# A change to a kernel

A Trainium2 kernel in raw Bass. Each change is traced through the code before it is run; then its result is given, and at the end why.

## The inputs

From the reference program:

~~~python
kernel_name = 'mk_lm_tower_d1_tok_ids1024_r4_c66f20'
~~~

The reference program's inputs, by name, type and shape:

~~~text
x: int32 [8, 512]
L0_tok_weight: float32 [8000, 256]
L0_attn_W_qkv: float32 [768, 256]
L0_attn_W_o: float32 [256, 256]
L0_ffn_gate_w: float32 [8, 256]
L0_ffn_expert_w: float32 [8, 256, 256]
~~~

## The kernel

This version passes the check below. Parts that the changes do not touch are left out, as marked.

~~~python
from contextlib import ExitStack
import numpy as np
import concourse.bass as bass
from concourse import mybir
F32 = mybir.dt.float32
BF16 = mybir.dt.bfloat16
I32 = mybir.dt.int32
U32 = mybir.dt.uint32
ALU = mybir.AluOpType
ACT = mybir.ActivationFunctionType
AX = mybir.AxisListType
P = 128
HEADS = 16
HEAD_DIM = 16
PAIRS = HEAD_DIM // 2
EPS = 1e-5
ROPE_THETA = 10000.0
NEG = -1e30
GROUP = 4
TERMS = [(0, 0), (0, 1), (0, 2), (1, 0), (1, 1), (2, 0)]
TROWS = len(TERMS) * HEAD_DIM
MROWS = 3
class Seq:
    def __init__(self, c, q=None):
        self.c, self.q = c, q
        self.index = c if q is None else 2 * q + c
        self.parity = c % 2
    def plus(self, n):
        return Seq(self.c + n, self.q)
class Signal:
    def __init__(self, sem, per, primed=0):
        self.sem, self.per, self.primed = sem, per, primed
    def due(self, s, n):
        return s.q is not None or s.c * self.per + n > 0
    def at(self, s, n):
        value = s.c * self.per + n + self.primed
        assert value > 0, "nothing to wait for, or prime it"
        return value if s.q is None else s.index * self.per + (n + self.primed)
def tower(nc, x, weight, w_qk, w_v, w_o, w_gate, w_exp, rope, ident, identb, mask, tables, out):
    B, S, _ = out.shape
    DEPTH, D = weight.shape
    C = D // P
    T = S // P
    E = w_gate.shape[2]
    G = HEADS // GROUP
    CAP = P + B * S
    W = 2 * D + 4
    NT = B * S // P + E
    NA = ((B - 1) * S // P - (E - 1)) // 4 * 4
    RT = 8
    RA = -(-NA // RT)
    assert NT % RT == 0 and RA < NT // RT and B % 2 == 0 and S == 512
    U1, U2 = [], []
    for i in range(T):
        n = min(GROUP, 512 // ((i + 1) * P))
        U1 += [(i, h, n) for h in range(0, GROUP, n)]
    for j in range(T):
        n = min(GROUP, 512 // ((T - j) * P))
        U2 += [(j, h, n) for h in range(0, GROUP, n)]
    N1, N2 = len(U1), len(U2)
    A1, A2 = N1 * G, N2 * G
    RING = 8
    assert N1 == N2 == 11
    LEAD = N1 + 7
    S1B, S2B, PVB, MB = 0, 3, 5, 6
    YB = (2, 3)
    with ExitStack() as ctx:
        def sb(name, shape, dt=F32):
            return ctx.enter_context(nc.sbuf_tensor(name, shape, dt))
        def signal(name, per, primed=0):
            return Signal(ctx.enter_context(nc.semaphore(name)), per, primed)
# ... lines 72 to 81 left out
        before = sb("before", [P, 2, P], BF16)
# ... lines 83 to 96 left out
        parts = sb("parts", [P, 3, 2, 2, S], BF16)
        qs = [sb(f"qs{p}", [TROWS + MROWS, HEADS, S], BF16) for p in range(2)]
        ks = [sb(f"ks{p}", [TROWS + MROWS, HEADS, S], BF16) for p in range(2)]
        VN = T * HEADS * 2 * HEAD_DIM
        vbuf = sb("vbuf", [P, max(2 * VN, RT * W)])
        vaug = [vbuf[:, p * VN:(p + 1) * VN].rearrange("p (i h d) -> p i h d", i=T, h=HEADS)
                for p in range(2)]
        negm = sb("negm", [P, 2, T, GROUP])
        mrest = sb("mrest", [P, 2, T, GROUP])
        mparts = sb("mparts", [P, 2, T, MROWS, GROUP], BF16)
        mrow = sb("mrow", [MROWS * GROUP, 2, S], BF16)
        probs = sb("probs", [P, RING, 512])
        oT = sb("oT", [P, 2, S])
        rden = sb("rden", [P, 2, T * GROUP])
        attn = sb("attn", [P, T, D])
        res = [sb(f"res{p}", [P, T, D]) for p in range(2)]
# ... lines 113 to 129 left out
        ps = ctx.enter_context(nc.psum_tensor("ps", [P, 8, 512], F32))
        NORM_STEPS = 2 * T + 2 + 3 * 3
# ... lines 132 to 159 left out
        mt_ps = signal("maxT_in_psum", G)
        mt_rdy = signal("maxT_ready", G)
        m_in = [signal(f"max_rows_in{p}", 16 * G // 2) for p in range(2)]
        s2_ps = signal("scoresT_in_psum", A2)
        exped = signal("exp_done", A2)
# ... lines 165 to 198 left out
        N_TA, N_TB = 17, 16
        N_INIT = 2
        routed_rows = nc.dram_tensor("routed_rows", (E * CAP + P, W), F32, kind="Internal").ap()
        out_rows = out.rearrange("b s d -> (b s) d")
        def schedule(engine, before_first, body, after_last):
            before_first(Seq(-1))
            body(Seq(0), True, False)
            with engine.Fori(0, B // 2 - 1) as q:
                body(Seq(1, q), False, False)
                body(Seq(2, q), False, False)
            body(Seq(B - 1), False, True)
            after_last(Seq(B - 1))
        def p_unit(k, u):
            j, _, n = u
            w = (T - j) * P
            return probs[:, k % RING, 0:n * w].rearrange("p (h w) -> p h w", w=w)
        def value(sig, rd, n):
            c, r = rd
            base_value = c * sig.per + n + sig.primed
            return base_value if r is None else r * sig.per + base_value
        def stack(engine, f, part, t):
            part_rdy = (high, middle, low)[part]
            engine.wait_ge(part_rdy.sem, part_rdy.at(f, t + 1))
            dst = (qs, ks)[t][f.parity]
            for n, term in enumerate(TERMS):
                if term[t] == part:
                    for eo in range(2):
                        r = 2 * n + eo
                        engine.dma_start(dst[r:TROWS:TROWS // PAIRS, :, :], parts[:, part, t, eo, :])\
                            .then_inc(stacked.sem, 16)
        def tile_no(rd, u):
            return rd[0] * RT + u if rd[1] is None else rd[1] * RT + (rd[0] * RT + u)
        def later_tiles(engine, tile):
            for n in range(NA, RA * RT):
                tile((n // RT, None), n % RT)
            with engine.Fori(0, NT // RT - RA) as r:
                for u in range(RT):
                    tile((RA, r), u)
        def misc(m):
            return MB + m % 2
        @block.sync
        def _(sp):
            sp.dma_start(ids_all[:, 0:B, :], x).then_inc(ids_in.sem, 16)
            for dst, src in ((idf, ident), (wqk, w_qk), (trig, rope), (wv, w_v)):
                sp.dma_start(dst[:], src).then_inc(consts.sem, 16)
            for dst, src in ((idb, identb), (causal, mask[0]), (rank, mask[1]),
                             (before, tables[0]), (cnt, tables[1]), (tok, tables[2]), (tab, tables[3]), (wg, w_gate)):
                sp.dma_start(dst[:], src).then_inc(consts2.sem, 16)
            for p in range(2):
                sp.dma_start(ks[p][TROWS:TROWS + MROWS, :, :], tables[4]).then_inc(consts2.sem, 16)
            def max_rows(s, g):
                sp.wait_ge(mt_rdy.sem, mt_rdy.at(s, g + 1))
                sp.dma_start(qs[s.parity][TROWS:TROWS + MROWS, g * GROUP:(g + 1) * GROUP, :],
                             mrow[:, g % 2, :]).then_inc(m_in[g % 2].sem, 16)
            def keep_residual(f, s):
                if h2_rdy.due(s, 0):
                    sp.wait_ge(h2_rdy.sem, h2_rdy.at(s, 0))
                sp.wait_ge(rows_in.sem, rows_in.at(f, 16 * T))
                sp.dma_start(res[f.parity][:, :, :], emb[f.parity][:, :, :]).then_inc(res_in.sem, 16)
            def start(s):
                f = s.plus(1)
                keep_residual(f, s)
                sp.dma_start(wo[:], w_o).then_inc(consts2.sem, 16)
                for part in range(3):
                    stack(sp, f, part, 0)
                max_rows(f, 0)
                sp.dma_start(we[:], w_exp).then_inc(experts_in.sem, 16)
            def pads(a, b):
                for e in range(a, b):
                    sp.dma_start(routed_rows[e * CAP:e * CAP + P, :].rearrange("p (a w) -> p a w", a=4),
                                 pad[:, :].unsqueeze(1).to_broadcast([P, 4, W // 4])).then_inc(padded.sem, 16)
            def body(s, first, last):
                f, b = s.plus(1), s.plus(-1)
                max_rows(s, 1)
                if last:
                    sp.wait_ge(pad_set.sem, 1)
                    pads(0, E // 2)
                if not last:
                    if s2_ps.due(s, 0):
                        sp.wait_ge(s2_ps.sem, s2_ps.at(s, 0))
                    stack(sp, f, 0, 0)
                    stack(sp, f, 1, 0)
                max_rows(s, 2)
                if last:
                    pads(E // 2, E + 1)
                if not last:
                    stack(sp, f, 0, 1)
                    stack(sp, f, 2, 0)
                    stack(sp, f, 1, 1)
                    stack(sp, f, 2, 1)
                    keep_residual(f, s)
                max_rows(s, 3)
                if not last:
                    max_rows(f, 0)
                if not first:
                    sp.wait_ge(routed.sem, routed.at(b, 16 * T))
                    sp.sem_inc(xr_free.sem, 1)
            schedule(sp, start, body, lambda s: None)
            def load(rd, u):
                row = sp.value_load(tiles[0:1, 0, bass.ds(tile_no(rd, u), 1)], min_val=0, max_val=E * CAP)
                if rd != (0, None):
                    sp.wait_ge(y_out[u].sem, value(y_out[u], rd, 0))
                sp.dma_start(xin[:, u, :], routed_rows[bass.ds(row, P), :]).then_inc(tile_in[u].sem, 16)
            sp.wait_ge(ta_step.sem, N_TA)
            sp.wait_ge(pv_done.sem, (B - 1) * pv_done.per)
            for n in range(NA):
                if n == VN // W:
                    sp.wait_ge(pv_done.sem, B * pv_done.per)
                load((n // RT, None), n % RT)
            sp.wait_ge(routed.sem, B * routed.per)
            sp.wait_ge(padded.sem, 16 * (E + 1))
            sp.wait_ge(tb_step.sem, N_TB)
# ... lines 311 to 314 left out
        def _(pool):
# ... lines 316 to 321 left out
            def gather_start(n):
                if rows_in.due(n, 0):
                    pool.wait_ge(rows_in.sem, rows_in.at(n, 0))
                pool.sem_inc(waited.sem, 1)
                nc.gpsimd.tensor_copy(ids[:, :], ids_all[:, n.c, :] if n.q is None else
                                      ids_all[:, bass.ds(n.index, 1), :].rearrange("p a i -> p (a i)"))\
                    .then_inc(ids_cp.sem, 1)
                nc.gpsimd.memset(emb[n.parity][:, :, :], 0.0).then_inc(emb_zero.sem, 1)
                pool.wait_ge(ids_cp.sem, ids_cp.at(n, 1))
                pool.wait_ge(emb_zero.sem, emb_zero.at(n, 1))
                pool.sem_inc(waited.sem, 1)
            def gather(n, i):
                nc.gpsimd.indirect_dma_start(
                    out=emb[n.parity][:, i, :], out_offset=None, in_=weight,
                    in_offset=bass.IndirectOffsetOnAxis(ap=ids[:, i:i + 1].bitcast(U32), axis=0),
                    bounds_check=DEPTH - 1, oob_is_err=False).then_inc(rows_in.sem, 16)
            def rope_sum(f, t, eo):
                pool.wait_ge(turned.sem, turned.at(f, 4 * t + eo + 3))
                if t == 0:
                    if low.due(f, 0):
                        pool.wait_ge(low.sem, low.at(f, 0))
                nc.gpsimd.tensor_tensor(qk[:, t, eo, :], turn[:, 2 * eo, :], turn[:, 2 * eo + 1, :],
                                        ALU.add if eo else ALU.subtract).then_inc(roped.sem, 1)
            def rest(f, t):
                pool.wait_ge(high.sem, high.at(f, t + 1))
                nc.gpsimd.tensor_tensor(qk[:, t, :, :], qk[:, t, :, :], parts[:, 0, t, :, :],
                                        ALU.subtract).then_inc(less.sem, 1)
            def low_part(f, t):
                pool.wait_ge(middle.sem, middle.at(f, t + 1))
                nc.gpsimd.tensor_tensor(parts[:, 2, t, :, :], qk[:, t, :, :], parts[:, 1, t, :, :],
                                        ALU.subtract).then_inc(low.sem, 1)
            def mask_unit(s, g, k):
                n = g * N2 + k
                pool.wait_ge(exped.sem, exped.at(s, n + 1))
                pool.sem_inc(waited.sem, 1)
                v = p_unit(n, U2[k])[:, :, 0:P]
                nc.gpsimd.affine_select(out=v, in_=v, compare_op=ALU.is_ge, fill=zero, base=0,
                                        pattern=[[0, U2[k][2]], [1, P]],
                                        channel_multiplier=-1).then_inc(masked.sem, 1)
            def base_tile(k, i):
                pool.wait_ge(xn2_rdy.sem, xn2_rdy.at(k, i + 1))
                nc.gpsimd.tensor_tensor(xr[:, i, D:2 * D], h2[:, i, :], xn2[:, i, :],
                                        ALU.add).then_inc(base.sem, 1)
            def route(k, i):
                if i == 0:
                    pool.wait_ge(p_rdy.sem, p_rdy.at(k, 1))
                    pool.wait_ge(base.sem, base.at(k, T))
                    pool.sem_inc(waited.sem, 1)
                nc.gpsimd.indirect_dma_start(
                    out=routed_rows, in_=xr[:, i, :], in_offset=None,
                    out_offset=bass.IndirectOffsetOnAxis(ap=pos[:, 1, i:i + 1].bitcast(U32), axis=0),
                    bounds_check=E * CAP - 1, oob_is_err=False).then_inc(routed.sem, 16)
            def start(s):
                f, n = s.plus(1), s.plus(2)
                for m in (f, n):
                    gather_start(m)
                    for i in range(T):
                        gather(m, i)
            def body(s, first, last):
                f, b, n = s.plus(1), s.plus(-1), s.plus(2)
                for t in range(A2):
                    mask_unit(s, t // N2, t % N2)
                    if not last:
                        if t == 0:
                            pool.wait_ge(res_in.sem, res_in.at(s, 16))
                            gather_start(n)
                        if 1 <= t < 1 + T:
                            gather(n, t - 1)
                        if t in (6, 7):
                            rope_sum(f, 0, t - 6)
                        if t == 9:
                            rest(f, 0)
                        if t in (13, 14):
                            rope_sum(f, 1, t - 13)
                        if t == 15:
                            low_part(f, 0)
                        if t == 17:
                            rest(f, 1)
                        if t == 21:
                            low_part(f, 1)
                    if not first:
                        if 33 <= t < 33 + T:
                            base_tile(b, t - 33)
                        if t in (41, 42) and not last:
                            route(b, t - 41)
                        if t == 43:
                            for i in range(0 if last else 2, T):
                                route(b, i)
            def scatter(rd, u):
                pool.wait_ge(y_rdy.sem, value(y_rdy, rd, u + 1))
                pool.sem_inc(waited.sem, 1)
                nc.gpsimd.indirect_dma_start(
                    out=out_rows, in_=y[:, u, :], in_offset=None,
                    out_offset=bass.IndirectOffsetOnAxis(ap=xin[:, u, 2 * D:2 * D + 1].bitcast(U32), axis=0),
                    bounds_check=B * S - 1, oob_is_err=False).then_inc(y_out[u].sem, 16)
            def scatters(a, b):
                for n in range(a, b):
                    scatter((n // RT, None), n % RT)
            def end(s):
                scatters(0, 5)
                for i in range(T):
                    base_tile(s, i)
                scatters(5, 8)
                for i in range(T):
                    route(s, i)
                scatters(8, NA)
# ... lines 428 to 430 left out
        def _(act):
            def copy(dst, src, done):
                nc.scalar.activation(dst, src, ACT.Copy).then_inc(done.sem, 1)
            def xT(n, c):
                act.wait_ge(xt_ps.sem, xt_ps.at(n, c + 1))
                if v_ps.due(n, 0):
                    act.wait_ge(v_ps.sem, v_ps.at(n, 0))
                copy(xnT[:, c, :], ps[:, misc(23 + 2 * c), :], xt_rdy)
            def v_half(s, k):
                f = s.plus(1)
                act.wait_ge(v_ps.sem, v_ps.at(f, k + 1))
                if pv_done.due(s, 0):
                    act.wait_ge(pv_done.sem, pv_done.at(s, 0))
                copy(vaug[f.parity][:, 2 * k:2 * k + 2, :, 0:HEAD_DIM],
                     ps[:, misc(12 + 3 * k), :].rearrange("p (i h d) -> p i h d", i=2, d=HEAD_DIM), v_rdy)
            def high_part(f, t):
                act.wait_ge(roped.sem, roped.at(f, 2 * t + 2))
                if stacked.due(f, 0):
                    act.wait_ge(stacked.sem, stacked.at(f, 0))
                copy(parts[:, 0, t, :, :], qk[:, t, :, :], high)
            def middle_part(f, t):
                act.wait_ge(less.sem, less.at(f, t + 1))
                copy(parts[:, 1, t, :, :], qk[:, t, :, :], middle)
            def max_row(s, g, bank):
                act.wait_ge(mt_ps.sem, mt_ps.at(s, g + 1))
                used = m_in[g % 2]
                if used.due(s, 16 * (g // 2)):
                    act.wait_ge(used.sem, used.at(s, 16 * (g // 2)))
                copy(mrow[:, g % 2, :], ps[0:MROWS * GROUP, bank, 0:S // 2].bitcast(BF16), mt_rdy)
            def exp_unit(s, g, k):
                n = g * N2 + k
                j, _, nh = U2[k]
                w = nh * (T - j) * P
                act.wait_ge(s2_ps.sem, s2_ps.at(s, n + 1))
                last_use = n - RING + 1 if n >= RING else n + (A2 - 1 - n) // RING * RING + 1 - A2
                if pv_done.due(s, last_use):
                    act.wait_ge(pv_done.sem, pv_done.at(s, last_use))
                nc.scalar.activation(probs[:, n % RING, 0:w], ps[:, S2B + n % 2, 0:w], ACT.Exp,
                                     scale=HEAD_DIM ** -0.5).then_inc(exped.sem, 1)
            def out_T(s, g):
                act.wait_ge(pv_done.sem, pv_done.at(s, (g + 1) * N2))
                if o_ps.due(s, g - 1):
                    act.wait_ge(o_ps.sem, o_ps.at(s, g - 1))
                copy(oT[:, g % 2, :], ps[:, PVB, :], ot_rdy)
            def attn_T(s, c):
                k = s.plus(-1)
                act.wait_ge(aT_ps.sem, aT_ps.at(k, c + 1))
                if g_ps.due(k, 0):
                    act.wait_ge(g_ps.sem, g_ps.at(k, 0))
                copy(bT[:, c, :], ps[:, misc(6 + c), :], aT_rdy)
            def x2_T(s, c):
                k = s.plus(-1)
                act.wait_ge(x2_ps.sem, x2_ps.at(k, c + 1))
                act.wait_ge(wo_ps.sem, wo_ps.at(k, 2))
                copy(bT[:, c, :], ps[:, misc(16 + c), :], x2_rdy)
            def start(s):
                f, n = s.plus(1), s.plus(2)
                xT(f, 0)
                xT(f, 1)
                act.wait_ge(s_init.sem, N_INIT)
                for t in range(2):
                    high_part(f, t)
                for t in range(2):
                    middle_part(f, t)
                for part in range(3):
                    stack(act, f, part, 1)
                v_half(s, 0)
                v_half(s, 1)
                max_row(f, 0, misc(19))
                xT(n, 0)
                xT(n, 1)
            def body(s, first, last):
                f, n = s.plus(1), s.plus(2)
                for t in range(A2):
                    g, k = t // N2, t % N2
                    exp_unit(s, g, k)
                    if k == 3 and not (first and g == 0):
                        out_T(s if g else s.plus(-1), (g - 1) % G)
                    if k == 5 and g < G - 1:
                        max_row(s, g + 1, misc((2, 8, 13)[g]))
                    if not last:
                        if t == 9:
                            high_part(f, 0)
                        if t == 12:
                            middle_part(f, 0)
                        if t == 16:
                            high_part(f, 1)
                        if t == 20:
                            middle_part(f, 1)
                        if t in (26, 31):
                            v_half(s, t // 31)
                        if t == 38:
                            max_row(f, 0, misc(19))
                        if t in (42, 43):
                            xT(n, t - 42)
                    if not first:
                        if t in (13, 15):
                            attn_T(s, t // 15)
                        if t in (34, 35):
                            x2_T(s, t - 34)
            def tile_T(rd, u):
                act.wait_ge(xi_ps.sem, value(xi_ps, rd, u + 1))
                act.wait_ge(y_ps.sem, value(y_ps, rd, u - 1))
                copy(xinT[:, u % 2, :, :].rearrange("p c n -> p (c n)"), ps[:, u % 2, 0:D], xi_rdy)
            def tiles_T(a, b):
                for n in range(a, b):
                    tile_T((n // RT, None), n % RT)
            def end(s):
                e = s.plus(1)
                out_T(s, G - 1)
                attn_T(e, 0)
                attn_T(e, 1)
                tiles_T(0, 6)
                x2_T(e, 0)
                x2_T(e, 1)
                tiles_T(6, NA)
            schedule(act, start, body, end)
            later_tiles(act, tile_T)
        @block.vector
        def _(dve):
# ... lines 551 to 553 left out
            for sig in (n_step[1], r_step, h2_rdy, y_rdy):
                dve.sem_inc(sig.sem, sig.primed)
            def norm(which, s, src, dst, ready, piece):
                step, st, agg, v = n_step[which], stats[:, which], mv[:, which], nv[:, which]
                done = [0, 1, 2, 3, 4, 8, 9, 10, 13, 16, 19][piece]
                def link(ins):
                    ins.then_inc(step.sem, 1)
                if piece < T:
                    link(nc.vector.bn_stats(st[:, piece, :], src[:, piece, :]))
                elif piece == 4:
                    dve.wait_ge(step.sem, step.at(s, done))
                    dve.sem_inc(waited.sem, 1)
                    for i in range(T):
                        link(nc.vector.bn_aggr(agg[:, i, :], st[:, i, :]))
                elif piece == 5:
                    dve.wait_ge(step.sem, step.at(s, done))
                    link(nc.vector.tensor_scalar(v[:, 0, :], agg[:, :, 1], EPS, None, ALU.add))
                elif piece == 6:
                    dve.wait_ge(step.sem, step.at(s, done))
                    link(nc.vector.tensor_scalar(v[:, 2, :].bitcast(I32), v[:, 0, :].bitcast(I32), -0.5,
                                                 float(0x5F3759DF), ALU.mult, ALU.add))
                elif piece < 10:
                    dve.wait_ge(step.sem, step.at(s, done))
                    link(nc.vector.tensor_tensor(v[:, 1, :], v[:, 2, :], v[:, 2, :], ALU.mult))
# ... lines 578 to 583 left out
                else:
                    assert done == step.per
                    dve.wait_ge(step.sem, step.at(s, done))
                    for i in range(T):
                        nc.vector.tensor_scalar(dst[:, i, :], src[:, i, :], agg[:, i, 0:1], v[:, 2, i:i + 1],
                                                ALU.subtract, ALU.mult).then_inc(ready.sem, 1)
            def front_norm(f, piece):
                if piece == 0:
                    dve.wait_ge(rows_in.sem, rows_in.at(f, 16 * T))
                if piece == 10:
                    if xt_ps.due(f, 0):
                        dve.wait_ge(xt_ps.sem, xt_ps.at(f, 0))
                norm(0, f, emb[f.parity], xn, xn_rdy, piece)
            def back_norm(k, piece):
                if piece < T:
                    dve.wait_ge(h2_rdy.sem, h2_rdy.at(k, piece // 2 + 1))
                if piece == 10:
                    if xr_free.due(k, 0):
                        dve.wait_ge(xr_free.sem, xr_free.at(k, 0))
                norm(1, k, h2, xn2, xn2_rdy, piece)
            def products(f, t, x_):
                dve.wait_ge(qk_ps.sem, qk_ps.at(f, 2 * t + x_ + 1))
                if roped.due(f, 2 * t):
                    dve.wait_ge(roped.sem, roped.at(f, 2 * t))
                for eo in range(2):
                    nc.vector.tensor_tensor(turn[:, 2 * eo + x_, :], ps[:, misc(4 * t + x_), :],
                                            trig[:, (eo + x_) % 2, :], ALU.mult).then_inc(turned.sem, 1)
            def maximum(s, g, k):
                i, h0, n = U1[k]
                at = g * N1 + k
                dve.wait_ge(s1_ps.sem, s1_ps.at(s, at + 1))
                nc.vector.tensor_reduce(
                    negm[:, g % 2, i, h0:h0 + n],
                    ps[:, S1B + at % 3, 0:n * (i + 1) * P].rearrange("p (h w) -> p h w", h=n),
                    AX.X, ALU.max, negate=True).then_inc(s1_max.sem, 1)
            def split_max(s, g):
                dve.wait_ge(s1_max.sem, s1_max.at(s, (g + 1) * N1))
                if mt_ps.due(s, g - 1):
                    dve.wait_ge(mt_ps.sem, mt_ps.at(s, g - 1))
                m, r, q = negm[:, g % 2, :, :], mrest[:, g % 2, :, :], mparts[:, g % 2, :, :, :]
                nc.vector.tensor_copy(q[:, :, 0, :], m).then_inc(m_step.sem, 1)
                dve.wait_ge(m_step.sem, m_step.at(s, 3 * g + 1))
                nc.vector.tensor_tensor(r, m, q[:, :, 0, :], ALU.subtract).then_inc(m_step.sem, 1)
                dve.wait_ge(m_step.sem, m_step.at(s, 3 * g + 2))
                nc.vector.tensor_copy(q[:, :, 1, :], r).then_inc(m_step.sem, 1)
                dve.wait_ge(m_step.sem, m_step.at(s, 3 * g + 3))
                nc.vector.tensor_tensor(q[:, :, 2, :], r, q[:, :, 1, :], ALU.subtract).then_inc(m_rdy.sem, 1)
            def divide(s, g, bank):
# ... lines 632 to 636 left out
                if g == 0:
                    if aT_ps.due(s, 0):
                        dve.wait_ge(aT_ps.sem, aT_ps.at(s, 0))
                w = GROUP * HEAD_DIM
                nc.vector.tensor_tensor(
                    attn[:, :, g * w:(g + 1) * w].rearrange("p i (h d) -> p i h d", d=HEAD_DIM),
                    ps[:, bank, :].rearrange("p (i h d) -> p i h d", i=T, d=2 * HEAD_DIM)[:, :, :, 0:HEAD_DIM],
                    r.rearrange("p (i h a) -> p i h a", i=T, a=1).to_broadcast([P, T, GROUP, HEAD_DIM]),
                    ALU.mult).then_inc(at_rdy.sem, 1)
            def residual(s, half):
                k = s.plus(-1)
                dve.wait_ge(wo_ps.sem, wo_ps.at(k, half + 1))
                dve.wait_ge(res_in.sem, res_in.at(k, 16))
                if base.due(k, 0):
                    dve.wait_ge(base.sem, base.at(k, 0))
                nc.vector.tensor_tensor(h2[:, 2 * half:2 * half + 2, :], res[k.parity][:, 2 * half:2 * half + 2, :],
                                        ps[:, misc(10 + half), :].rearrange("p (i d) -> p i d", i=2),
                                        ALU.add).then_inc(h2_rdy.sem, 1)
            def over(v):
                return v.unsqueeze(2).to_broadcast([P, T, E])
# ... lines 657 to 694 left out
            def ahead(s, t):
                n = t + LEAD
                return (s if n < A1 else s.plus(1)), n // N1 % G, n % N1
            def start(s):
                f, n = s.plus(1), s.plus(2)
                for piece in range(11):
                    front_norm(f, piece)
                dve.wait_ge(consts.sem, 16 * N_CONST)
                for t in range(2):
# ... lines 704 to 717 left out
                dve.wait_ge(consts2.sem, 16 * N_CONST2)
                for piece in range(11):
                    front_norm(n, piece)
                for t in range(A1 - LEAD, A1):
                    maximum(*ahead(s, t))
                    if t == A1 - LEAD + N1 - 1:
                        split_max(f, 0)
            def body(s, first, last):
                f, b, n = s.plus(1), s.plus(-1), s.plus(2)
                for t in range(A1):
                    if not last or t + LEAD < A1:
                        maximum(*ahead(s, t))
                    if t % N1 == 3 and not (last and t // N1 == G - 1):
                        split_max(*ahead(s, t)[0:2])
                    if not last:
                        if t in (1, 4):
                            products(f, 0, t // 4)
                        if t in (9, 12):
                            products(f, 1, t // 12)
                        for piece in {16: (0,), 17: (1,), 18: (2, 3), 20: (4, 5), 22: (6, 7), 23: (8,),
                                      33: (9,), 34: (10,)}.get(t, ()):
                            front_norm(n, piece)
                    if not first:
                        if t == 7:
                            divide(b, G - 1, misc(3))
                        if t in (20, 23):
                            residual(s, t // 23)
                        for piece in {21: (0,), 22: (1,), 24: (2, 3), 26: (4, 5), 27: (6, 7), 28: (8,), 30: (9,),
                                      31: (10,)}.get(t, ()):
                            back_norm(b, piece)
                        if t == 37:
                            choose(s)
                        if t == 39:
                            positions(s)
                    if t in (18, 29, 40):
                        divide(s, t // N1 - 1, misc((9, 14, 21)[t // N1 - 1]))
            k = [0]
            def cut(at, n):
                return tab[:, at:at + n]
# ... lines 757 to 765 left out
            def step(sig, ins):
                ins.then_inc(sig.sem, 1)
                k[0] += 1
                dve.wait_ge(sig.sem, k[0])
            def tile_counts(sig, limits, op):
                step(sig, nc.vector.tensor_tensor(counts, cnt[0:1, :], starts, ALU.subtract))
                f = tw[:, 0, 0:E * 32].rearrange("p (e k) -> p e k", k=32)
                step(sig, nc.vector.tensor_tensor(f, counts.unsqueeze(2).to_broadcast([1, E, 32]),
                                                  limits.unsqueeze(1).to_broadcast([1, E, 32]), op))
                step(sig, nc.vector.tensor_reduce(per, f, AX.X, ALU.add))
            def tile_ends(sig):
                t = tw[:, 1, 0:E * E].rearrange("p (e f) -> p e f", f=E)
                step(sig, nc.vector.tensor_tensor(t, below, per.unsqueeze(1).to_broadcast([1, E, E]), ALU.mult))
                step(sig, nc.vector.tensor_reduce(ends, t, AX.X, ALU.add))
            def tile_experts(sig, n):
                o = tw[:, 2, 0:n * E].rearrange("p (j e) -> p j e", e=E)
                step(sig, nc.vector.tensor_tensor(o, ends.unsqueeze(1).to_broadcast([1, n, E]),
                                                  number[:, 0:n].unsqueeze(2).to_broadcast([1, n, E]), ALU.is_le))
                step(sig, nc.vector.tensor_reduce(expert[:, 0:n], o, AX.X, ALU.add))
            def tile_hops(sig, n):
                o = tw[:, 2, 0:n * E].rearrange("p (j e) -> p j e", e=E)
                w = tw[:, 3, 0:n * E].rearrange("p (j e) -> p j e", e=E)
                step(sig, nc.vector.tensor_tensor(w, o, hop.unsqueeze(1).to_broadcast([1, n, E]), ALU.mult))
                step(sig, nc.vector.tensor_reduce(row[:, 0:n], w, AX.X, ALU.add))
# ... lines 790 to 805 left out
            def later_tile_counts():
                sig = tb_step
                tile_counts(sig, fills, ALU.is_gt)
                step(sig, nc.vector.tensor_tensor(per, per, done[:, :], ALU.subtract))
                tile_ends(sig)
# ... lines 811 to 824 left out
            def tile_sum(rd, u):
                dve.wait_ge(y_ps.sem, value(y_ps, rd, u + 1))
                nc.vector.tensor_tensor(y[:, u, :], ps[:, YB[u % 2], 0:D], xin[:, u, D:2 * D],
                                        ALU.add).then_inc(y_rdy.sem, 1)
            def tile_sums(a, b):
                for n in range(a, b):
                    tile_sum((n // RT, None), n % RT)
            def end(s):
# ... lines 833 to 836 left out
                residual(e, 1)
                for piece in range(11):
                    back_norm(s, piece)
                    if 5 <= piece < 10:
                        tile_sums(piece - 5, piece - 4)
                tile_sums(5, 6)
                choose(e)
# ... lines 844 to 852 left out
        def _(pe):
# ... lines 854 to 856 left out
            def turn_rows(src, bank, c, done):
                for i in range(T):
                    mm = pe.transpose(ps[:, bank, i * P:(i + 1) * P], src[:, i, c * P:(c + 1) * P], idf[:, :])
                mm.then_inc(done.sem, 1)
            def turn_xn(n, c):
                pe.wait_ge(xn_rdy.sem, xn_rdy.at(n, T))
                turn_rows(xn, misc(23 + 2 * c), c, xt_ps)
            def project_qk(f, n, c):
                mm = pe.matmul(ps[:, misc((0, 1, 4, 5)[n]), :], wqk[:, c, n, :], xnT[:, c, :],
                               start=(c == 0), stop=(c == C - 1))
                if c == C - 1:
                    mm.then_inc(qk_ps.sem, 1)
            def tokens_by(src, w, bank, tile, done):
                for c in range(C):
                    mm = pe.matmul(ps[:, bank, tile % 2 * D:(tile % 2 + 1) * D], src[:, c, tile * P:(tile + 1) * P],
                                   w[:, c, :], start=(c == 0), stop=(c == C - 1))
                if tile % 2:
                    mm.then_inc(done.sem, 1)
            def turn_max(s, g, bank):
                pe.wait_ge(m_rdy.sem, m_rdy.at(s, g + 1))
                view = ps[0:MROWS * GROUP, bank, 0:S // 2].bitcast(BF16)
                for i in range(T):
                    mm = pe.transpose(view[:, i * P:(i + 1) * P],
                                      mparts[:, g % 2, i, :, :].rearrange("p a h -> p (a h)"), idb[:, :])
                mm.then_inc(mt_ps.sem, 1)
            def turn_out(s, g, bank):
                pe.wait_ge(ot_rdy.sem, ot_rdy.at(s, g + 1))
                for i in range(T):
                    mm = pe.transpose(ps[:, bank, i * P:(i + 1) * P], oT[:, g % 2, i * P:(i + 1) * P], idf[:, :])
                mm.then_inc(o_ps.sem, 1)
            def pass1_unit(s, g, k):
# ... lines 888 to 894 left out
                if s1_max.due(s, read):
                    pe.wait_ge(s1_max.sem, s1_max.at(s, read))
                q, kk = qs[s.parity], ks[s.parity]
                for x_ in range(n):
                    hd = g * GROUP + h0 + x_
                    pe.matmul(ps[:, bank, x_ * w:(x_ + 1) * w], q[0:TROWS, hd, i * P:(i + 1) * P],
                              kk[0:TROWS, hd, 0:w], start=True, stop=False)
                    mm = pe.matmul(ps[:, bank, (x_ + 1) * w - P:(x_ + 1) * w], idb[:, :],
                                   causal[:, :], start=False, stop=True)
                mm.then_inc(s1_ps.sem, 1)
            def pass2_unit(s, g, k):
# ... lines 906 to 908 left out
                if k == 0:
                    pe.wait_ge(m_in[g % 2].sem, m_in[g % 2].at(s, 16 * (g // 2 + 1)))
                if exped.due(s, at - 1):
                    pe.wait_ge(exped.sem, exped.at(s, at - 1))
                for x_ in range(n):
                    hd = g * GROUP + h0 + x_
                    mm = pe.matmul(ps[:, S2B + at % 2, x_ * w:(x_ + 1) * w],
                                   ks[s.parity][:, hd, j * P:(j + 1) * P], qs[s.parity][:, hd, j * P:S],
                                   start=True, stop=True)
                mm.then_inc(s2_ps.sem, 1)
            def pv(s, g, j):
# ... lines 920 to 925 left out
                for k in units:
                    _, h0, nh = U2[k]
                    pr = p_unit(g * N2 + k, U2[k])
                    for x_ in range(nh):
                        hh = h0 + x_
                        mm = pe.matmul(ps[32 * hh:32 * hh + 32, PVB, j * P:S],
                                       vaug[s.parity][:, j, g * GROUP + hh, :], pr[:, x_, :],
                                       start=(j == 0), stop=(j == T - 1))
                    mm.then_inc(pv_done.sem, 1)
            def gates(s):
                k = s.plus(-1)
                pe.wait_ge(x2_rdy.sem, x2_rdy.at(k, C))
                for i in range(T):
                    for c in range(C):
                        mm = pe.matmul(ps[:, misc(18), i * E:(i + 1) * E], bT[:, c, i * P:(i + 1) * P],
                                       wg[:, c, :], start=(c == 0), stop=(c == C - 1))
                mm.then_inc(g_ps.sem, 1)
            def ranks(s):
                pe.wait_ge(g_step.sem, g_step.at(s.plus(-1), g_step.per))
                for i in range(T + 1):
                    for j in range(min(i + 1, T)):
                        mm = pe.matmul(ps[:, misc(18), (T + i) * E:(T + i + 1) * E],
                                       before[:, 0 if i == j else 1, :], onehot[:, j, :],
                                       start=(j == 0), stop=(j == min(i, T - 1)))
                mm.then_inc(r_ps.sem, 1)
            def ahead(s, t):
                n = t + LEAD
                return (s if n < A1 else s.plus(1)), n // N1 % G, n % N1
            def start(s):
# ... lines 955 to 977 left out
                for t in range(A1 - LEAD, A1):
                    pass1_unit(*ahead(s, t))
                    if t == A1 - 5:
                        pe.wait_ge(v_rdy.sem, v_rdy.at(f, 2))
                        turn_max(f, 0, misc(19))
                pe.wait_ge(mt_rdy.sem, mt_rdy.at(f, 1))
                turn_xn(n, 0)
                pe.wait_ge(xt_rdy.sem, xt_rdy.at(n, 1))
                turn_xn(n, 1)
            def body(s, first, last):
                f, b, n = s.plus(1), s.plus(-1), s.plus(2)
                for t in range(A2):
# ... lines 990 to 1023 left out
                    if t in (8, 9) and not last:
                        pe.wait_ge(mt_rdy.sem, mt_rdy.at(s, 2))
                        project_qk(f, 2, t - 8)
                    if t in (11, 12) and not last:
# ... lines 1028 to 1032 left out
                    if t == 13 and not first:
# ... lines 1034 to 1036 left out
                        else:
                            pe.wait_ge(mt_rdy.sem, mt_rdy.at(s, 2))
                        turn_rows(attn, misc(6), 0, aT_ps)
                    if t == 15 and not first:
# ... lines 1041 to 1055 left out
                    if t in (19, 20) and not first:
                        pe.wait_ge(aT_rdy.sem, aT_rdy.at(b, C))
                        pe.wait_ge(mt_rdy.sem, mt_rdy.at(s, 3))
                        tokens_by(bT, wo, misc(10), t - 19, wo_ps)
                    if t in (22, 23) and not first:
                        pe.wait_ge(at_rdy.sem, at_rdy.at(s, 1))
                        tokens_by(bT, wo, misc(11), t - 20, wo_ps)
                    if t in (25, 26) and not last:
                        if first:
                            pe.wait_ge(mt_rdy.sem, mt_rdy.at(s, 3))
                        else:
                            pe.wait_ge(h2_rdy.sem, h2_rdy.at(b, 1))
# ... lines 1068 to 1080 left out
                    if t in (30, 31) and not last:
                        pe.wait_ge(mt_rdy.sem, mt_rdy.at(s, 4))
                        tokens_by(xnT, wv, misc(15), t - 28, v_ps)
                    if t == 34 and not first:
# ... lines 1085 to 1087 left out
                    if t == 35 and not first:
                        if last:
                            pe.wait_ge(mt_rdy.sem, mt_rdy.at(s, 4))
                        else:
                            pe.wait_ge(v_rdy.sem, v_rdy.at(f, 2))
# ... lines 1093 to 1103 left out
                    if t == 40:
                        if not last:
                            pe.wait_ge(mt_rdy.sem, mt_rdy.at(f, 1))
                        else:
                            pe.wait_ge(x2_rdy.sem, x2_rdy.at(b, 2))
# ... lines 1109 to 1115 left out
            def turn_tile(rd, u):
                pe.wait_ge(tile_in[u].sem, value(tile_in[u], rd, 16))
                for c in range(C):
                    mm = pe.transpose(ps[:, u % 2, c * P:(c + 1) * P], xin[:, u, c * P:(c + 1) * P], idf[:, :])
                mm.then_inc(xi_ps.sem, 1)
            def expert_tile(rd, u):
                e = pe.value_load(tiles[0:1, 1, bass.ds(tile_no(rd, u), 1)], min_val=0, max_val=E - 1)
                pe.wait_ge(xi_rdy.sem, value(xi_rdy, rd, u + 1))
                pe.wait_ge(y_rdy.sem, value(y_rdy, rd, u - 1))
                for c in range(C):
                    mm = pe.matmul(ps[:, YB[u % 2], 0:D], xinT[:, u % 2, c, :],
                                   we[:, c, bass.ds(e, 1), :].rearrange("p a d -> p (a d)"),
                                   start=(c == 0), stop=(c == C - 1))
                mm.then_inc(y_ps.sem, 1)
            def expert_tiles(a, b):
                for n in range(a, b):
                    if n + 1 < NA:
                        turn_tile(((n + 1) // RT, None), (n + 1) % RT)
                    expert_tile((n // RT, None), n % RT)
# ... lines 1135 to 1161 left out
            def later_tile(rd, u):
                if u == 0 or (rd, u) == ((NA // RT, None), NA % RT):
                    turn_tile(rd, u)
                if u + 1 < RT:
                    turn_tile(rd, u + 1)
                expert_tile(rd, u)
            later_tiles(pe, later_tile)
def kernel(x, L0_tok_weight, L0_attn_W_qkv, L0_attn_W_o, L0_ffn_gate_w, L0_ffn_expert_w):
# ... lines 1170 to 1172 left out
    D = L0_tok_weight.shape[1]
    B, S = x.shape
    E = L0_ffn_gate_w.shape[0]
    C = D // P
    def chunks(w_t):
        return np.ascontiguousarray(w_t.reshape(C, P, -1).transpose(1, 0, 2))
# ... lines 1179 to 1191 left out
    before = np.stack([np.triu(np.ones((P, P)), 1), np.ones((P, P))], axis=1).astype(ml_dtypes.bfloat16)
    cnt = np.tile(np.arange(E, dtype=np.float32) * cap + P, (P, 1))
# ... lines 1194 to 1197 left out
    rank = np.tile(np.arange(E, 0, -1, dtype=np.float32), (P, 1))
# ... lines 1199 to 1208 left out
    t = {n: nc.dram_tensor(f"in_{n}", a.shape, mybir.dt.from_np(a.dtype), kind="ExternalInput").ap()
         for n, a in arrays.items()}
    out = nc.dram_tensor("out", (B, S, D), F32, kind="ExternalOutput").ap()
# ... lines 1212 to 1216 left out
~~~

## The check

Each version is built for the chip and then run in the instruction-level simulator with its race detector on. The run must end, and the outputs must be finite and agree with the reference within bounds. A version can fail by a data race, a semaphore race, a deadlock, NaN or inf, wrong values, a read of memory that it has not written, or a refusal by the build. The simulator fills memory that was never written with NaN and refuses most reads of bytes that still belong to an earlier tile.

## Change 1, to the kernel above

~~~diff
--- before.py
+++ after.py
@@ -246,10 +246,6 @@
                 sp.dma_start(dst[:], src).then_inc(consts2.sem, 16)
             for p in range(2):
                 sp.dma_start(ks[p][TROWS:TROWS + MROWS, :, :], tables[4]).then_inc(consts2.sem, 16)
-            def max_rows(s, g):
-                sp.wait_ge(mt_rdy.sem, mt_rdy.at(s, g + 1))
-                sp.dma_start(qs[s.parity][TROWS:TROWS + MROWS, g * GROUP:(g + 1) * GROUP, :],
-                             mrow[:, g % 2, :]).then_inc(m_in[g % 2].sem, 16)
             def keep_residual(f, s):
                 if h2_rdy.due(s, 0):
                     sp.wait_ge(h2_rdy.sem, h2_rdy.at(s, 0))
@@ -261,7 +257,6 @@
                 sp.dma_start(wo[:], w_o).then_inc(consts2.sem, 16)
                 for part in range(3):
                     stack(sp, f, part, 0)
-                max_rows(f, 0)
                 sp.dma_start(we[:], w_exp).then_inc(experts_in.sem, 16)
             def pads(a, b):
                 for e in range(a, b):
@@ -269,27 +264,19 @@
                                  pad[:, :].unsqueeze(1).to_broadcast([P, 4, W // 4])).then_inc(padded.sem, 16)
             def body(s, first, last):
                 f, b = s.plus(1), s.plus(-1)
-                max_rows(s, 1)
                 if last:
                     sp.wait_ge(pad_set.sem, 1)
-                    pads(0, E // 2)
+                    pads(0, E + 1)
                 if not last:
                     if s2_ps.due(s, 0):
                         sp.wait_ge(s2_ps.sem, s2_ps.at(s, 0))
                     stack(sp, f, 0, 0)
                     stack(sp, f, 1, 0)
-                max_rows(s, 2)
-                if last:
-                    pads(E // 2, E + 1)
-                if not last:
+                    stack(sp, f, 2, 0)
                     stack(sp, f, 0, 1)
-                    stack(sp, f, 2, 0)
                     stack(sp, f, 1, 1)
                     stack(sp, f, 2, 1)
                     keep_residual(f, s)
-                max_rows(s, 3)
-                if not last:
-                    max_rows(f, 0)
                 if not first:
                     sp.wait_ge(routed.sem, routed.at(b, 16 * T))
                     sp.sem_inc(xr_free.sem, 1)
@@ -384,9 +371,10 @@
                     if not last:
                         if t == 0:
                             pool.wait_ge(res_in.sem, res_in.at(s, 16))
+                        if t == 22:
                             gather_start(n)
-                        if 1 <= t < 1 + T:
-                            gather(n, t - 1)
+                        if 23 <= t < 23 + T:
+                            gather(n, t - 23)
                         if t in (6, 7):
                             rope_sum(f, 0, t - 6)
                         if t == 9:
@@ -457,6 +445,10 @@
                 if used.due(s, 16 * (g // 2)):
                     act.wait_ge(used.sem, used.at(s, 16 * (g // 2)))
                 copy(mrow[:, g % 2, :], ps[0:MROWS * GROUP, bank, 0:S // 2].bitcast(BF16), mt_rdy)
+            def max_rows(s, g):
+                act.wait_ge(mt_rdy.sem, mt_rdy.at(s, g + 1))
+                act.dma_start(qs[s.parity][TROWS:TROWS + MROWS, g * GROUP:(g + 1) * GROUP, :],
+                              mrow[:, g % 2, :]).then_inc(m_in[g % 2].sem, 16)
             def exp_unit(s, g, k):
                 n = g * N2 + k
                 j, _, nh = U2[k]
@@ -497,6 +489,7 @@
                 v_half(s, 0)
                 v_half(s, 1)
                 max_row(f, 0, misc(19))
+                max_rows(f, 0)
                 xT(n, 0)
                 xT(n, 1)
             def body(s, first, last):
@@ -508,6 +501,8 @@
                         out_T(s if g else s.plus(-1), (g - 1) % G)
                     if k == 5 and g < G - 1:
                         max_row(s, g + 1, misc((2, 8, 13)[g]))
+                    if k == 6 and g < G - 1:
+                        max_rows(s, g + 1)
                     if not last:
                         if t == 9:
                             high_part(f, 0)
@@ -521,6 +516,8 @@
                             v_half(s, t // 31)
                         if t == 38:
                             max_row(f, 0, misc(19))
+                        if t == 39:
+                            max_rows(f, 0)
                         if t in (42, 43):
                             xT(n, t - 42)
                     if not first:
@@ -734,8 +731,8 @@
                             products(f, 0, t // 4)
                         if t in (9, 12):
                             products(f, 1, t // 12)
-                        for piece in {16: (0,), 17: (1,), 18: (2, 3), 20: (4, 5), 22: (6, 7), 23: (8,),
-                                      33: (9,), 34: (10,)}.get(t, ()):
+                        for piece in {33: (0,), 34: (1,), 35: (2, 3), 36: (4, 5), 37: (6, 7), 38: (8,),
+                                      39: (9,), 40: (10,)}.get(t, ()):
                             front_norm(n, piece)
                     if not first:
                         if t == 7:
~~~

### Trace

1. The diff in order.
   - SP: `max_rows` goes away (semaphores `mt_rdy`, `m_in`; destination `qs` rows 96..98; source `mrow`), in start and body.
   - SP last body: both pad ranges become `pads(0, E + 1)`.
   - SP body: `stack(sp, f, 2, 0)` now precedes `stack(sp, f, 0, 1)` (`parts`, `qs`, `ks`, `stacked`).
   - Pool: `gather_start(n)` moves from t=0 to 22 and the gathers from 1..4 to 23..26 (`ids`, `emb`, `rows_in`). The `res_in` wait stays at t=0.
   - ACT: gains `max_rows`, in start after `max_row(f, 0)`, and in the body at k=6 (t=6, 17, 28) and t=39.
   - DVE: `front_norm(n)` pieces move from 16..34 to 33..40.

2. New DMA against its source. `max_row` copies into `mrow[:, g % 2, :]` and increments `mt_rdy`. ACT then runs `act.wait_ge(mt_rdy.sem, mt_rdy.at(s, g + 1))` before the DMA. With G=4 and s=0: t=5 makes count 2 and t=6 waits for 2; t=16 makes 3 and t=17 waits for 3; t=27 makes 4 and t=28 waits for 4; t=38 makes 5 and t=39 waits for 5. ACT has produced each count itself, so it cannot block for ever, and the DMA sees finished bytes.

3. Can `mrow` be overwritten while a DMA still reads it? Each `m_in` has per 32. `max_row(s,2)` waits `m_in[0].at(s,16)`, `max_row(s,3)` waits `m_in[1].at(s,16)`, and `max_row(f,0)` waits `m_in[0].at(f,0)`, the full 32 per step of s. Each is a full count of the preceding DMA on that half. The Trainium skill's DMA page says only the full 16 means that all data landed, and warns about two DMAs in flight on one semaphore. Here the second DMA of either semaphore is issued only after the first one's full count, so neither PE's wait nor ACT's can be filled by a mixture.

4. Can the new DMA hit `qs` rows still being read? Rows 96..98 are read only by pass 2, since pass 1 takes `q[0:TROWS]`. At t=6 of s the destination has parity s, last read by pass 2 of s-2. ACT already waited `s2_ps.at(s, 7)`. At t=39 the destination has parity f, last read by s-1, and ACT has waited `s2_ps.at(s, 40)`. Matmuls complete in program order, so all of those reads are over. The other direction is PE's wait on `m_in[g % 2].at(s, 16 * (g // 2 + 1))` before k=0 of each group.

5. Does that PE wait close a cycle? Pass 2 unit 11 waits `exped.at(s, 10)` besides `m_in[1]`. ACT issues the DMA at t=6 right after exp unit 6. Unit 22 is served at t=17, unit 33 at t=28, and unit 0 of f at t=39, all before the exp that already gates those units. In the start, the DMA precedes `xT(n, 0)`. `max_row(s,3)` at ACT t=27 needs the group 3 split, which DVE does at t=25 (25+18=43, group 3). No cycle.

6. SP lost its `mt_rdy` waits. Were those guarding the stacks? The writes to `qs`/`ks[f.parity]` rows 0..95 must follow the passes of s-1. `s2_ps.at(s, 0)` remains, and it covers every pass 2 matmul of s-1 and the pass 1 matmuls before them. For s=0 it is not due, and f=1 has had no earlier user. For s=1 it is 44. `parts` is guarded from the ACT side by `stacked.at(f, 0)`. Each stack keeps its own part wait.

7. Does the new stack order block? `stack(f,2,0)` needs `low.at(f,1)`, from pool t=15. That pool step needs `middle.at(f,1)` from ACT t=12, which needs `less` from pool t=9. None waits for a stack of f. `high_part(f,1)` waits `roped.at(f,4)`, pool t=14, and `stacked.at(f,0)`, the prior sequence. The total of increments is unchanged. Pass 1's `stacked` wait is in left-out lines, so whether it uses partial counts is not visible.

8. Pads: `pad_set` is still waited for, the same E+1 DMAs increment `padded`, and final value 16*(E+1) stands. Row ranges are `e * CAP` to `e * CAP + P`, while `cnt` starts routed rows at P past each, so the early pads do not overlap routing. In the start, `we` is loaded without the earlier `mt_rdy` wait. Its declaration is left out, and no printed line shows other users of those bytes before it.

9. Gathers: `gather_start(n)` zeroes `emb[n.parity]`, the buffer of s. The residual copy of s is covered by `res_in.at(s, 16)`, passed at t=0. The norm reads of s by DVE ended in body s-2 or in start, upstream of the exp results pool waits for. `ids` is rewritten only after `rows_in.at(n, 0)`, full completion of earlier gathers. The gathers wait for `ids_cp` and `emb_zero`. For n=B at s=B-2 the same ids index is used as earlier.

10. Does DVE at t=33 wait for a gather that needs DVE? `rows_in.at(n, 16*T)` needs pool t=26, so `exped` 27, so pass 2 unit 26 in group 2, whose split came at DVE t=14. PE steps up to there use divides at DVE t=18 and maxima no later than DVE has done by 32. SP's `keep_residual(f, s)` uses the older f and lies outside this chain.

11. Norm pieces: all eleven remain in order, 0,1,2,3,4,5,6,7,8,9,10, with `n_step[0]` waits intact. `back_norm` uses index 1 of `stats`, `mv`, `nv`, so there is no sharing. Piece 10 at t=40 waits `xt_ps.at(n, 0)`, transposes of f, long done.

12. Does `turn_xn(n, 0)` on PE now come too early for piece 10? Its line in body is left out. It writes `misc(23)`, bank 7, the bank that `misc(21)` gives `divide(s, 2)`, read by DVE at t=40. DVE runs piece 10 before that divide in the same trip, and PE prints its bank-7 guard for the preceding use at t=40. ACT consumes `xt_ps` at t=42. A transpose respecting the bank must already follow DVE's t=40, so the later `xn_rdy` adds no new backward dependency.

13. What remains after the reduction: the riskiest new access is the ACT-issued write of `qs[f.parity]` rows 96..98 at t=39, closed by `s2_ps.at(s, n + 1)` in `exp_unit`. The scheduling move of `xn` to t=40 depends partly on an unprinted PE position, but its bank use fits. No printed line yields a race, cycle, or changed value. The forecast is a pass.

Verdict before the run: it passes the check (chance of passing: 86 in 100).

### Result

The version passed the check.

## Why change 1 passed

A near version failed with a semaphore race:

~~~text
SemaphoreRace: SP (I-178) increments semaphore 109:residual_in from 32 to 48 and is not ordered after Pool (I-8553)'s wait for it >= 32, which can be met by SP (I-117) (incremented it to 32) and also by this update: on hardware the wait may pass after either.
~~~

From that version to this one:

~~~diff
--- before.py
+++ after.py
@@ -370,6 +370,7 @@
                     mask_unit(s, t // N2, t % N2)
                     if not last:
+                        if t == 0:
+                            pool.wait_ge(res_in.sem, res_in.at(s, 16))
                         if t == 22:
-                            pool.wait_ge(res_in.sem, res_in.at(s, 16))
                             gather_start(n)
                         if 23 <= t < 23 + T:
~~~

The weak point is `res_in`. For s=1 Pool waits `res_in.at(s, 16)` = 32. The next SP increment, 32 to 48, comes from `keep_residual(f, s)` in the same body. It must be ordered after Pool's wait or after the increments that the wait counted, or that wait could be met by either increment. The message reports this race.

In this version the wait stands at `t == 0`. Afterwards Pool runs `rope_sum` at 6 and 7 and `low_part(f, 0)` and `low_part(f, 1)` at 15 and 21. SP's `stack(sp, f, 2, 1)` waits `low.at(f, 2)`, so the `keep_residual` issued behind it follows Pool's wait.

The near version waited at `t == 22`, after the last Pool signal that the stacks need. SP could then issue the next residual copy with nothing showing that Pool had passed or that the increment to 32 had come. The message names exactly this pair: the increment to 48 and the wait for 32.

The early wait still protects the late `gather_start(n)`: the memset of `emb[n.parity]` follows it in Pool's program, and count 32 means that the residual copy has read that buffer. The skill's DMA page adds that two DMAs in flight on one semaphore can fill each other's count; a mixed count on the chip is not run.

The trace in hindsight. The forecast was right. Step 9 came nearest: it used `res_in.at(s, 16)` "passed at t=0" to protect the bytes of `emb`, but never asked whether SP's next increment is ordered after that wait. Step 7 named `low.at(f,1)` from t=15 for deadlock only, and did not carry it, or `low.at(f, 2)` from t=21, to `keep_residual`. Step 10 set `keep_residual(f, s)` outside its chain. So the real risk was left open. Step 12 rested on the left-out position of `turn_xn(n, 0)`, and step 7 left open the pass 1 `stacked` wait; the pass settles both for the simulator.

To carry over. When work guarded by a semaphore wait moves later in a loop, check whether the wait itself may move: it must stay ahead of the signals that let the producer issue its next increment of that semaphore, unless that increment is ordered after the ones that the wait counts.
